# A change to a kernel

A Trainium2 kernel in Tile for eight cores. Each change is traced through the code before it is run; then its result is given, and at the end why.

## The inputs

From the reference program:

~~~python
kernel_name = 'mk_decoder_postln_d1_seqx_r4_af434f'
~~~

The reference program's inputs, by name, type and shape, before any split over the cores:

~~~text
x: bfloat16 [8, 256, 512]
ctx_512: bfloat16 [8, 256, 128]
L0_attn_w_in: bfloat16 [2048, 512]
L0_attn_w_out: bfloat16 [512, 1024]
L0_attn_conv_w: bfloat16 [1024, 1, 4]
L0_attn_conv_b: bfloat16 [1024]
L0_attn_D: bfloat16 [1024]
L0_xattn_Wq: bfloat16 [512, 512]
L0_xattn_Wkv_expand: bfloat16 [1024, 128]
L0_xattn_Wout: bfloat16 [512, 512]
L0_ffn_W_router: bfloat16 [512, 8]
L0_ffn_We_gate: bfloat16 [8, 512, 352]
L0_ffn_We_up: bfloat16 [8, 512, 352]
L0_ffn_We_down: bfloat16 [8, 352, 512]
L0_ffn_Ws_gate: bfloat16 [512, 704]
L0_ffn_Ws_up: bfloat16 [512, 704]
L0_ffn_Ws_down: bfloat16 [704, 512]
~~~

## The kernel

This version passes the check below.

~~~python
import random
import concourse.bass as bass
import concourse.tile as tile
from concourse import mybir
from concourse.masks import make_identity
from concourse.libnrt import PhysicalAddress
from concourse.replica_groups import get_dma_mask_from_physical, logical_to_physical_core_id
BF = mybir.dt.bfloat16
F32 = mybir.dt.float32
ACT = mybir.ActivationFunctionType
ALU = mybir.AluOpType
AX = mybir.AxisListType
NEG = -1.0e30
EVERY = 14.8
CAP = 56
START = 11.9
SEED, ODDS = 323, 0.03
LIMIT = 0x42600000
def input_shard_spec():
    b = ("core_a", "core_b", "hbm")
    h, ab = "hbm", ("core_a", "core_b")
    return {"x": (b, None, None), "ctx_512": (b, None, None), "L0_attn_w_out": (None, b), "L0_attn_D": (b,),
            "L0_xattn_Wq": (h, ab), "L0_xattn_Wout": (h, ab), "L0_xattn_Wkv_expand": (b, None)}
def is_ap(x):
    return hasattr(x, "tensor") and hasattr(x, "free_size")
class Lane:
    def __init__(self, board, engine, kind):
        self.board, self.engine, self.kind, self.free = board, engine, kind, 0.0
    def __getattr__(self, name):
        f = getattr(self.engine, name)
        if name in ("dma_start", "remote_dma"):
            return f
        def call(*a, **k):
            aps = [x for x in list(a) + list(k.values()) if is_ap(x)]
            out = k["out"] if "out" in k else aps[0]
            self.board.note(self, name, out, [x for x in aps if x is not out], k)
            return f(*a, **k)
        return call
    def cost(self, name, out, ins, k):
        n = max(x.free_size() for x in [out] + ins)
        psum = any("PSUM" in str(x.space) for x in [out] + ins)
        half = all("bfloat16" in str(x.dtype) for x in [out] + ins)
        scal = sum(1 for x in ins if x.free_size() == 1 and n > 1)
        if self.kind == "act":
            return n / 1200.0 + (0.051 if psum else 0.093) + 0.093 * scal
        if self.kind == "pool":
            return 0.505 if k.get("op") == ALU.pow else n / 500.0 + 0.08 if name == "tensor_tensor" else n / 980.0 + 0.05
        wide = any(s == 0 for x in ins for s, c in list(x.ap)[1:] if c > 1)
        fast = half and name in ("tensor_copy", "tensor_tensor", "tensor_scalar") and not wide and not (psum and name == "tensor_tensor")
        return n / (1920.0 if fast else 960.0) + (0.12 if name == "reciprocal" else 0.065) + (0.0 if fast else 0.05) * scal
class Board:
    def __init__(self, pe):
        self.pe, self.now, self.keys, self.posted, self.ready, self.last, self.aside = pe, 0.0, {}, [], {}, 0.0, False
        self.slots, self.read, self.gate, self.count = [], {}, {}, {}
        self.turn = random.Random(SEED)
    def note(self, lane, name, out, ins, k):
        start = max([lane.free] + [self.ready.get(x.tensor.name, 0.0) for x in ins])
        lane.free = start + lane.cost(name, out, ins, k)
        self.ready[out.tensor.name] = lane.free + 0.13
        for x in ins:
            self.read[x.tensor.name] = lane.free + 0.13
        if not self.aside:
            self.last = max(self.last, lane.free + 0.13)
    def slot(self, tile):
        name = tile.tensor.name
        if len(self.slots) == 8:
            old = min(self.slots, key=lambda n: self.read.get(n, 1e9))
            self.slots.remove(old)
            self.gate[name] = self.read.get(old, 0.0)
        self.slots.append(name)
    def step(self, o, ins, cols, rows, share):
        self.now = max([self.now, self.gate.get(o.tensor.name, 0.0)] + [self.ready.get(x.tensor.name, 0.0) for x in ins])
        k = int((self.now + START) / 3.4133)
        busy = [self.count.get(k - i, 4096.0 if k - i < 4 else 0.0) > 3060 for i in (1, 2)]
        ns = 0.8333 if not busy[0] else 0.4167 if not busy[1] or k == 4 else 0.5128
        cost = max(cols, 48) * ns * 0.001 / share
        self.count[k] = self.count.get(k, 0.0) + cols * rows / 128.0
        self.now += cost
        self.ready[o.tensor.name] = self.now + 0.19
    def matmul(self, o, lhsT, rhs, **kw):
        rows = lhsT.shape[0]
        self.step(o, [lhsT, rhs], o.free_size(), rows, 4 if rows == 32 else 2 if o.shape[0] == 64 else 1)
        self.pe.matmul(o, lhsT, rhs, **kw)
    def transpose(self, o, i, ident):
        self.step(o, [i], o.free_size(), 128, 1)
        self.pe.transpose(o, i, ident)
    def post(self, key):
        self.posted.append(key)
    def at(self, *xs):
        return "side", max([x if isinstance(x, float) else self.ready.get(x.tensor.name, 0.0) for x in xs])
    def spawn(self, chain):
        self.live.append([0.0, None, chain, True])
    def run(self, *chains):
        live = self.live = [[0.0, None, c, False] for c in chains]
        while live:
            for c in live:
                if c[1] in self.keys:
                    c[0], c[1] = max(c[0], self.keys[c[1]]), None
            can = [c for c in live if c[1] is None]
            assert can, [c[1] for c in live]
            side = [c for c in can if c[3] and c[0] <= self.now]
            order = sorted(side, key=lambda c: c[0]) if side else sorted(can, key=lambda c: max(c[0], self.now))
            best = order[0]
            if len(order) > 1 and order[1][0] <= self.now and self.turn.random() < ODDS:
                best = order[1]
            if not side:
                self.now = max(self.now, best[0])
            self.last = best[0]
            try:
                y = next(best[2])
            except StopIteration:
                live.remove(best)
                y = None
            done = max(self.last, best[0] if best[3] else self.now)
            for key in self.posted:
                self.keys[key] = done
            self.posted = []
            best[3] = False
            if isinstance(y, tuple):
                if y[0] == "on":
                    best[1] = y[1]
                else:
                    best[0], best[3] = max(best[0], y[1]), y[0] == "side"
            else:
                best[0] = done if y is None else self.now + y
def kernel(tc, ins, outs):
    nc = tc.nc
    out = outs[0]
    D = nc.sync
    T = Board(nc.tensor)
    V, S, G = Lane(T, nc.vector, "dve"), Lane(T, nc.scalar, "act"), Lane(T, nc.gpsimd, "pool")
    E = mybir.EngineType
    with tc.sbuf_pool(name="w", bufs=1) as wp, tc.sbuf_pool(name="a", bufs=1) as ap_, \
            tc.sbuf_pool(name="r", bufs=4) as rp, tc.psum_pool(name="ps", bufs=8) as pp, \
            tc.manual_schedule(engines={E.PE, E.Activation, E.DVE, E.SP, E.Pool}):
        def ps(shape, dtype=F32):
            t = pp.tile(shape, dtype, name="ps", tag="ps")
            T.slot(t[:])
            return t
        def evac(o, i, key=None):
            key = key or ("evac", o.tensor.name, o.offset)
            def chain():
                yield T.at(i)
                a, v = (max(e.free, T.now) + e.cost("tensor_copy", o, [i], {}) for e in (S, V))
                if a < v:
                    S.copy(o, i)
                else:
                    V.tensor_copy(o, i)
                T.post(key)
            T.spawn(chain())
            return "on", key
        zero = wp.tile([128, 512], BF, name="zero", tag="SG")
        V.memset(zero[:], 0.0)
        idle = ps([128, 512])
        for i in range(6):
            nc.tensor.matmul(idle[:], zero[:, 0:128], zero[:], start=True, stop=True, skip_group_check=True)
        ident = wp.tile([128, 128], BF, name="ident")
        make_identity(nc, ident[:])
        x_sb = ap_.tile([128, 2, 512], BF, name="x_sb")
        D.dma_start(out=x_sb[:], in_=ins["x"][0].rearrange("(t p) c -> p t c", p=128))
        win_n = wp.tile([128, 16, 512], BF, name="win_n", tag="A")
        win_src = ins["L0_attn_w_in"].rearrange("(k p) c -> p k c", p=128)
        def load_win(q, i):
            q.dma_start(out=win_n[:, 2 * i:2 * i + 2, :], in_=win_src[:, 2 * i:2 * i + 2, :])
        load_win(S, 0)
        load_win(D, 1)
        load_win(S, 4)
        wo_s = wp.tile([128, 4, 128], BF, name="wo_s")
        D.dma_start(out=wo_s[:], in_=ins["L0_attn_w_out"].rearrange("(k p) d -> p k d", p=128))
        wq_s = wp.tile([128, 2, 128], BF, name="wq_s")
        S.dma_start(out=wq_s[:], in_=ins["L0_xattn_Wq"].rearrange("(k p) d -> p k d", p=128))
        wx_s = wp.tile([128, 2, 128], BF, name="wx_s")
        D.dma_start(out=wx_s[:], in_=ins["L0_xattn_Wout"].rearrange("(k p) d -> p k d", p=128))
        wkv_s = wp.tile([128, 128], BF, name="wkv_s")
        S.dma_start(out=wkv_s[:], in_=ins["L0_xattn_Wkv_expand"][:, :])
        for i in (5, 2, 3, 6, 7):
            load_win(D, i)
        dd = wp.tile([128, 1], BF, name="dd")
        G.dma_start(out=dd[:], in_=ins["L0_attn_D"].rearrange("(p k) -> p k", k=1), allow_slow_non_contiguous=True)
        cwr = wp.tile([8, 4 * 128], BF, name="cwr")
        G.dma_start(out=cwr[:], in_=ins["L0_attn_conv_w"].rearrange("(k p) o j -> k (p o j)", p=128))
        cbr = wp.tile([8, 128], BF, name="cbr")
        G.dma_start(out=cbr[:], in_=ins["L0_attn_conv_b"].rearrange("(k p) -> k p", p=128))
        ctx_sb = ap_.tile([128, 2, 128], BF, name="ctx_sb")
        D.dma_start(out=ctx_sb[:], in_=ins["ctx_512"][0].rearrange("(t p) c -> p t c", p=128))
        mine = wp.tile([128, 1152], BF, name="mine", tag="Q1")
        wr = wp.tile([128, 4, 8], BF, name="wr")
        D.dma_start(out=wr[:], in_=ins["L0_ffn_W_router"].rearrange("(k p) e -> p k e", p=128))
        turn = wp.tile([1, 8], BF, name="turn")
        def heavy_loads():
            D.dma_start(out=turn[:], in_=mine[0:1, 0:8])
            for o, i in heavy:
                D.dma_start(out=o, in_=i)
        heavy = []
        wsg = wp.tile([128, 4, 704], BF, name="wsg")
        heavy.append((wsg[:], ins["L0_ffn_Ws_gate"].rearrange("(k p) h -> p k h", p=128)))
        wsu = wp.tile([128, 4, 704], BF, name="wsu")
        heavy.append((wsu[:], ins["L0_ffn_Ws_up"].rearrange("(k p) h -> p k h", p=128)))
        wsd = wp.tile([128, 6, 512], BF, name="wsd")
        V.memset(wsd[0:64, 5, :], 0.0)
        heavy.append((wsd[:, 0:5, :], ins["L0_ffn_Ws_down"][0:640, :].rearrange("(k p) h -> p k h", p=128)))
        heavy.append((wsd[64:128, 5, :], ins["L0_ffn_Ws_down"][640:704, :]))
        weg = wp.tile([128, 4, 2816], BF, name="weg")
        weu = wp.tile([128, 4, 2816], BF, name="weu")
        wed = wp.tile([128, 8, 3, 512], BF, name="wed", tag="A")
        wed_src = ins["L0_ffn_We_down"]
        for e in range(8):
            heavy.append((weg[:, :, 352 * e:352 * e + 352], ins["L0_ffn_We_gate"][e].rearrange("(k p) h -> p k h", p=128)))
            heavy.append((weu[:, :, 352 * e:352 * e + 352], ins["L0_ffn_We_up"][e].rearrange("(k p) h -> p k h", p=128)))
        for i in range(2):
            es = slice(4 * i, 4 * i + 4)
            for c in range(2):
                heavy.append((wed[:, es, c, :], wed_src[es, 128 * c:128 * c + 128, :].rearrange("e p c -> p e c")))
            heavy.append((wed[32:128, es, 2, :], wed_src[es, 256:352, :].rearrange("e p c -> p e c")))
        mask = wp.tile([128, 4, 128], BF, name="mask")
        G.memset(mask[:], 0.0)
        G.affine_select(out=mask[:], in_=mask[:], compare_op=ALU.is_ge, fill=NEG, base=0, pattern=[[0, 4], [-1, 128]], channel_multiplier=1)
        tri = wp.tile([128, 128], BF, name="tri")
        G.memset(tri[:], 1.0)
        G.affine_select(out=tri[:], in_=tri[:], compare_op=ALU.is_ge, fill=0.0, base=0, pattern=[[1, 128]], channel_multiplier=-1)
        iota_f = wp.tile([128, 128], F32, name="iota_f")
        G.iota(iota_f[:], pattern=[[1, 128]], base=1, channel_multiplier=0, allow_small_or_imprecise_dtypes=True)
        iota = wp.tile([128, 64], BF, name="iota")
        mhalf = wp.tile([128, 1], F32, name="mhalf")
        V.memset(mhalf[:], -0.5)
        every = wp.tile([128, 8, 1152], BF, name="every", tag="EV")
        xT = wp.tile([128, 4, 256], BF, name="xT", tag="XT")
        p = ps([128, 4, 256], BF)
        for t in range(2):
            for c in range(4):
                T.transpose(p[:, c, 128 * t:128 * t + 128], x_sb[:, t, 128 * c:128 * c + 128], ident[:])
        V.tensor_copy(xT[:, 0:2], p[:, 0:2])
        S.copy(xT[:, 2:4], p[:, 2:4])
        def own_share():
            p = ps([128, 8, 128], BF)
            p2 = ps([128, 128], BF)
            for c in range(4):
                T.transpose(p[:, c, :], wo_s[:, c, :], ident[:])
            for c in range(2):
                T.transpose(p[:, 4 + c, :], wq_s[:, c, :], ident[:])
                T.transpose(p[:, 6 + c, :], wx_s[:, c, :], ident[:])
            T.transpose(p2[:], wkv_s[:], ident[:])
            V.tensor_scalar(mine[:, 0:512], p[:, 0:4, :].rearrange("p a b -> p (a b)"), dd[:], None, op0=ALU.mult)
            S.copy(mine[:, 512:1024], p[:, 4:8, :].rearrange("p a b -> p (a b)"))
            V.tensor_copy(mine[:, 1024:1152], p2[:])
            with tc.collective(replica_groups=[list(range(8))], shared_outs=[every[:]], sems=1) as cc:
                cc.remote_dma_broadcast_einops(every[:], mine[:], remote_sem=cc.sems[0], repeat="R p f -> S p R f")
                cc.wait_inc(cc.sems[0], 16, acquire=[every[:]])
            heavy_loads()
        cw = wp.tile([128, 4, 8], F32, name="cw")
        selb = wp.tile([8, 8, 128], BF, name="selb", tag="Q2")
        sel4 = wp.tile([128, 4, 128], BF, name="sel4")
        def taps():
            p = ps([128, 4, 8], BF)
            for j in range(4):
                T.transpose(p[:, j, :], cwr[:].rearrange("k (p j) -> k p j", j=4)[:, :, j], ident[0:8, 0:8])
            V.tensor_copy(cw[:], p[:])
            V.tensor_copy(selb[:], ident[0:8, 0:8].unsqueeze(2).broadcast_to([8, 8, 128]))
            G.tensor_copy(iota[:], iota_f[:, 0:64])
            G.tensor_copy(sel4[:, :, :], ident[:, 0:4].unsqueeze(2).broadcast_to([128, 4, 128]))
            for r in range(1, 4):
                G.tensor_copy(sel4[32 * r:32 * r + 32, :, :], ident[32 * r:32 * r + 32, 32 * r:32 * r + 4].unsqueeze(2).broadcast_to([32, 4, 128]))
        diag = wp.tile([128, 8, 4, 128], BF, name="diag", tag="DG")
        def mkdiag(dt):
            for k in range(4):
                if k == 2:
                    S.activation(diag[:, dt, k, :], ident[:], ACT.Copy, scale=cw[:, k, dt:dt + 1])
                else:
                    (V if k < 2 else G).tensor_scalar(diag[:, dt, k, :], ident[:], cw[:, k, dt:dt + 1], None, op0=ALU.mult)
        winT = wp.tile([128, 4, 2048], BF, name="winT", tag="B")
        xi = [wp.tile([128, 8, 132], BF, name="xi%d" % t, tag="XI%d" % t) for t in range(2)]
        V.memset(xi[0][:, :, 0:4], 0.0)
        hT = [ap_.tile([128, 8, 128], BF, name="hT%d" % t) for t in range(2)]
        def win_T(i):
            p = ps([128, 4, 256], BF)
            for j in range(2):
                for c in range(4):
                    T.transpose(p[:, c, 128 * j:128 * j + 128], win_n[:, 2 * i + j, 128 * c:128 * c + 128], ident[:])
            evac(winT[:, :, 256 * i:256 * i + 256], p[:], ("win", i))
        def silu(z):
            w = rp.tile([128, 512], BF, name="w", tag="w", bufs=4)
            S.activation(w[:], z, ACT.Silu)
            return w
        def win_chain():
            for n, i in enumerate((0, 1, 4, 5, 2, 3, 6, 7)):
                yield ("at", 0.8 * n + (1.6 if n > 2 else 0.0))
                win_T(i)
                if n == 2:
                    yield 0.0
                    own_share()
                    yield 0.0
                    taps()
                if n > 2:
                    for j in ((0, 1, 2), (3, 4), (5,), (6,), (7,))[n - 3]:
                        mkdiag(j)
        def mixer(t):
            ts_ = slice(128 * t, 128 * t + 128)
            sg = []
            for g in (0, 2, 1, 3):
                yield ("on", ("win", 2 * g))
                p = ps([128, 4, 128])
                for j in range(4):
                    if j == 2:
                        yield ("on", ("win", 2 * g + 1))
                    o = 512 * g + 128 * j
                    for c in range(4):
                        T.matmul(p[:, j, :], winT[:, c, o:o + 128], xT[:, c, ts_], start=(c == 0), stop=(c == 3))
                    yield 0.0
                if g < 2:
                    if t == 1 and g == 0:
                        yield ("on", ("xi", 0, 1))
                        G.tensor_copy(xi[1][:, :, 0:4], xi[0][:, :, 128:132])
                    evac(xi[t][:, 4 * g:4 * g + 4, 4:132], p[:], ("xi", t, g))
                else:
                    sg.append(silu(p[:].rearrange("p a b -> p (a b)")))
            if t == 1:
                warm = rp.tile([128, 1], F32, name="warm", bufs=1)
                S.activation(warm[:], mhalf[:], ACT.Exp)
                T.post("exp")
                for i in range(4):
                    G.memset(wed[0:32, 2 * i:2 * i + 2, 2, :], 0.0)
            for g in range(2):
                yield ("on", ("xi", t, g))
                p = ps([128, 4, 128])
                T.matmul(p[:], cbr[:], selb[:, 4 * g:4 * g + 4, :], start=True, stop=False, skip_group_check=True)
                for j in range(4):
                    for k in range(4):
                        T.matmul(p[:, j, :], diag[:, 4 * g + j, k, :], xi[t][:, 4 * g + j, 1 + k:129 + k], start=False, stop=(k == 3), skip_group_check=True)
                    yield 0.0
                def gate(g, z):
                    h = hT[t][:, 4 * g:4 * g + 4, :].rearrange("p a b -> p (a b)")
                    if t == 0:
                        sc = silu(z)
                        yield T.at(sc[:], sg[g][:])
                        V.tensor_tensor(h, sc[:], sg[g][:], op=ALU.mult)
                    else:
                        yield T.at(z, S.free)
                        th = rp.tile([128, 512], F32, name="th", tag="th", bufs=2)
                        S.activation(th[:], z, ACT.Tanh, scale=0.5)
                        yield T.at(th[:], V.free)
                        w = rp.tile([128, 512], BF, name="w", tag="w", bufs=4)
                        V.scalar_tensor_tensor(w[:], th[:], 1.0, z, op0=ALU.add, op1=ALU.mult)
                        yield T.at(w[:])
                        V.scalar_tensor_tensor(h, w[:], 0.5, sg[g][:], op0=ALU.mult, op1=ALU.mult)
                    T.post(("hT", t, g))
                T.spawn(gate(g, p[:].rearrange("p a b -> p (a b)")))
            yield 0.0
            yield ("on", ("hT", t, 0))
            yield ("at", EVERY)
            p = ps([128, 512])
            T.matmul(p[:], ident[:], x_sb[:, t, :], start=True, stop=False)
            for k in range(8):
                if k == 4:
                    yield ("on", ("hT", t, 1))
                T.matmul(p[:], hT[t][:, k, :], every[:, k, 0:512], start=False, stop=(k == 7))
            yield from layernorm_split(p[:], x1h[:, t, :], x1l[:, t, :], ("x1l", t))
        ctxT = ap_.tile([128, 256], BF, name="ctxT")
        kT = ap_.tile([128, 4, 256], BF, name="kT")
        va = ap_.tile([128, 2, 16, 33], BF, name="va")
        def ctx_kv():
            yield ("at", 7.5)
            p = ps([128, 2, 128], BF)
            for t in range(2):
                T.transpose(p[:, t, :], ctx_sb[:, t, :], ident[:])
            yield evac(ctxT[:], p[:].rearrange("p a b -> p (a b)"))
            yield ("at", EVERY)
            done = []
            for i in range(2):
                p = ps([128, 2, 256])
                for j in range(2):
                    T.matmul(p[:, j, :], every[:, 2 * i + j, 1024:1152], ctxT[:], start=True, stop=True)
                done.append(evac(kT[:, 2 * i:2 * i + 2, :], p[:]))
                yield 0.0
            V.memset(va[:, :, :, 32:33], 1.0)
            for t in range(2):
                p = ps([128, 16, 32])
                T.matmul(p[:].rearrange("p a b -> p (a b)"), ctxT[:, 128 * t:128 * t + 128], every[:, 4:8, 1024:1152], start=True, stop=True)
                done.append(evac(va[:, t, :, 0:32], p[:]))
                yield 0.0
            yield from done
            T.post("kv")
        def ln_stats(v):
            st = rp.tile([128, 6], F32, name="st")
            V.bn_stats(st[:], v)
            mv = rp.tile([128, 2], F32, name="mv")
            V.bn_aggr(mv[:], st[:])
            rs = rp.tile([128, 1], F32, name="rs")
            V.tensor_scalar(rs[:], mv[:, 1:2], 1e-5, None, op0=ALU.add)
            G.tensor_tensor(rs[:], rs[:], mhalf[:], op=ALU.pow)
            return mv, rs
        def layernorm_split(v, hi, lo, key):
            yield T.at(v)
            mv, rs = ln_stats(v)
            yield T.at(rs[:])
            V.tensor_scalar(hi, v, mv[:, 0:1], rs[:], op0=ALU.subtract, op1=ALU.mult)
            done = V.free + 0.13
            nb = rp.tile([128, 1], F32, name="nb")
            V.scalar_tensor_tensor(nb[:], mv[:, 0:1], -1.0, rs[:], op0=ALU.mult, op1=ALU.mult)
            def rest():
                yield T.at(nb[:])
                y32 = rp.tile([128, 512], F32, name="y32", bufs=2)
                S.activation(y32[:], v, ACT.Identity, bias=nb[:], scale=rs[:])
                yield T.at(y32[:])
                G.tensor_tensor(lo, y32[:], hi, op=ALU.subtract)
                T.post(key)
            T.spawn(rest())
            yield ("at", done)
        def transpose_act(dst, src):
            p = ps([128, 4, 128], BF)
            for c in range(4):
                T.transpose(p[:, c, :], src[:, 128 * c:128 * c + 128], ident[:])
            yield evac(dst, p[:])
        x1h = ap_.tile([128, 2, 512], BF, name="x1h")
        x1l = ap_.tile([128, 2, 512], BF, name="x1l")
        x1T = ap_.tile([128, 2, 4, 128], BF, name="x1T")
        x2h = ap_.tile([128, 2, 512], BF, name="x2h")
        x2l = ap_.tile([128, 2, 512], BF, name="x2l")
        x2T = ap_.tile([128, 2, 4, 128], BF, name="x2T")
        x2lT = wp.tile([128, 2, 4, 128], BF, name="x2lT", tag="XT")
        pTb = wp.tile([128, 2, 16, 128], BF, name="pTb", tag="DG")
        pTa = wp.tile([128, 16, 128], BF, name="pTa", tag="C")
        isd = 1.0 / (32.0 ** 0.5)
        def attention(t):
            nk = 128 * (t + 1)
            tp = 4 if t == 0 else 2
            yield from transpose_act(x1T[:, t], x1h[:, t, :])
            qT = rp.tile([128, 4, 128], BF, name="qT", bufs=2)
            p = ps([128, 4, 128])
            for j in range(4):
                for c in range(4):
                    T.matmul(p[:, j, :], every[:, 2 * c + j // 2, 512 + 128 * (j % 2):640 + 128 * (j % 2)], x1T[:, t, c, :], start=(c == 0), stop=(c == 3))
            on_qT = evac(qT[:], p[:])
            def masked(banks):
                for r in range(4):
                    T.matmul(banks[r][:, :, nk - 128:nk], ident[:], mask[:, 0:tp, :], start=True, stop=False, skip_group_check=True)
            if t == 0:
                yield 0.0
                banks = [ps([128, tp, nk]) for r in range(4)]
                masked(banks)
            yield on_qT
            yield ("on", "kv")
            nm = rp.tile([128, 4, 32], BF, name="nm", bufs=2)
            V.memset(nm[:], 0.0)
            for t0 in range(0, 4, tp):
                if t0 or t:
                    banks = [ps([128, tp, nk]) for r in range(4)]
                    masked(banks)
                for j in range(tp):
                    for r in range(4):
                        rr = slice(32 * r, 32 * r + 32)
                        T.matmul(banks[r][:, j, :], qT[rr, t0 + j, :], kT[rr, t0 + j, 0:nk], start=False, stop=(j == tp - 1), skip_group_check=True)
                for r in range(4):
                    yield T.at(banks[r][:], V.free)
                    V.tensor_reduce(nm[:, r, t0:t0 + tp], banks[r][:], axis=AX.X, op=ALU.max, negate=True)
                yield None if t0 + tp == 4 else 0.0
            p = ps([128, 128], BF)
            T.transpose(p[:], nm[:].rearrange("p a b -> p (a b)"), ident[:])
            nmT = rp.tile([128, 128], BF, name="nmT", bufs=2)
            on_nmT = evac(nmT[:], p[:])
            yield 0.0
            pT = [pTa[:]] if t == 0 else [pTb[:, 0], pTb[:, 1]]
            for kt in range(t + 1):
                yield 0.0
                ks = slice(128 * kt, 128 * kt + 128)
                banks = [ps([128, 4, 128]) for r in range(4)]
                for j in range(4):
                    for r in range(4):
                        rr = slice(32 * r, 32 * r + 32)
                        T.matmul(banks[r][:, j, :], kT[rr, j, ks], qT[rr, j, :], start=(j == 0), stop=False, skip_group_check=True)
                yield on_nmT
                for j in range(4):
                    for r in range(4):
                        rr = slice(32 * r, 32 * r + 32)
                        T.matmul(banks[r][:, j, :], sel4[rr, j, :], nmT[rr, :], start=False, stop=(j == 3), skip_group_check=True)
                yield ("on", "exp")
                def causal(r, pr, when):
                    yield ("side", when)
                    if max(V.free, when) + 0.4 < max(G.free, when) + 0.6:
                        V.tensor_tensor(pr, pr, tri[:].unsqueeze(1).broadcast_to([128, 4, 128]), op=ALU.mult)
                    else:
                        G.affine_select(out=pr, in_=pr, compare_op=ALU.is_ge, fill=0.0, base=0, pattern=[[0, 4], [1, 128]], channel_multiplier=-1)
                    T.post(("causal", t, r))
                for r in range(4):
                    yield T.at(banks[r][:], S.free)
                    pr = pT[kt][:, 4 * r:4 * r + 4, :]
                    S.activation(pr, banks[r][:], ACT.Exp, scale=isd)
                    if kt == t:
                        T.spawn(causal(r, pr, S.free + 0.13))
            for r in range(4):
                yield ("on", ("causal", t, r))
            po = [ps([128, 8, 33]), ps([128, 8, 33])]
            for h in [4 * j + r for i in range(2) for r in range(4) for j in (2 * i, 2 * i + 1)]:
                r, j = h % 4, h // 4
                for kt in range(t + 1):
                    T.matmul(po[h // 8][:, h % 8, :], pT[kt][:, 4 * r + j, :], va[:, kt, h, :], start=(kt == 0 and h in (0, 8)), stop=(kt == t), skip_group_check=True)
            o_n = rp.tile([128, 16, 32], BF, name="o_n", bufs=2)
            rc = rp.tile([128, 16], F32, name="rc")
            for i, q in enumerate(po):
                yield T.at(q[:])
                V.reciprocal(rc[:, 8 * i:8 * i + 8], q[:, :, 32])
                V.tensor_tensor(o_n[:, 8 * i:8 * i + 8, :], q[:, :, 0:32], rc[:, 8 * i:8 * i + 8].unsqueeze(2).broadcast_to([128, 8, 32]), op=ALU.mult)
            yield
            oT = rp.tile([128, 4, 128], BF, name="oT", bufs=2)
            yield from transpose_act(oT[:], o_n[:].rearrange("p a b -> p (a b)"))
            yield ("on", ("x1l", t))
            p = ps([128, 512])
            T.matmul(p[:], ident[:], x1h[:, t, :], start=True, stop=False)
            T.matmul(p[:], ident[:], x1l[:, t, :], start=False, stop=False)
            for c in range(4):
                T.matmul(p[:], oT[:, c, :], every[:, 2 * c:2 * c + 2, 768:1024], start=False, stop=(c == 3))
            yield from layernorm_split(p[:], x2h[:, t, :], x2l[:, t, :], ("x2l", t))
            yield from transpose_act(x2T[:, t], x2h[:, t, :])
            T.post(("x2T", t))
            yield 0.0
            yield ("on", ("x2l", t))
            yield from transpose_act(x2lT[:, t], x2l[:, t, :])
        most = rp.tile([1, 1], F32, name="most", bufs=1)
        def router(t, st):
            p = ps([128, 8])
            for c in range(4):
                T.matmul(p[:], x2T[:, t, c, :], wr[:, c, :], start=(c == 0), stop=False)
            for c in range(4):
                T.matmul(p[:], x2lT[:, t, c, :], wr[:, c, :], start=False, stop=(c == 3))
            yield T.at(p[:])
            lg = p
            m8 = rp.tile([128, 8], F32, name="m8")
            V.max(m8[:], lg[:])
            mk = rp.tile([128, 8], BF, name="mk%d" % t, bufs=1)
            V.tensor_scalar(mk[:], lg[:], m8[:, 1:2], None, op0=ALU.is_ge)
            mask_done = V.free + 0.13
            ex = rp.tile([128, 8], F32, name="ex")
            V.tensor_scalar(ex[:], lg[:], m8[:, 0:1], None, op0=ALU.subtract)
            sm = rp.tile([128, 1], F32, name="sm")
            def soft():
                yield T.at(ex[:])
                S.activation(ex[:], ex[:], ACT.Exp, accum_out=sm[:])
                T.post(("ex", t))
            T.spawn(soft())
            yield ("at", mask_done)
            p = ps([128, 8])
            T.matmul(p[:], tri[:], mk[:], start=True, stop=True)
            pos = rp.tile([128, 8], BF, name="pos%d" % t, bufs=1)
            yield T.at(p[:])
            V.tensor_tensor(pos[:], p[:], mk[:], op=ALU.mult)
            P = rp.tile([128, 8, CAP], BF, name="P", bufs=2)
            V.tensor_tensor(P[:], iota[:, 0:CAP].unsqueeze(1).broadcast_to([128, 8, CAP]), pos[:].unsqueeze(2).broadcast_to([128, 8, CAP]), op=ALU.is_equal)
            cmb = rp.tile([128, 8], BF, name="cmb%d" % t, bufs=1)
            Pc = rp.tile([128, 8, 64], BF, name="Pc", bufs=2)
            G.memset(Pc[:, :, CAP:64], 0.0)
            def weighted():
                yield ("on", ("ex", t))
                yield T.at(sm[:])
                V.reciprocal(sm[:], sm[:])
                V.scalar_tensor_tensor(cmb[:], ex[:], sm[:], mk[:], op0=ALU.mult, op1=ALU.mult)
                yield T.at(cmb[:])
                G.tensor_tensor(Pc[:, :, 0:CAP], P[:], cmb[:].unsqueeze(2).broadcast_to([128, 8, CAP]), op=ALU.mult)
                T.post(("Pc", t))
            T.spawn(weighted())
            st["P"], st["Pc"], st["mk"], st["pos"], st["cmb"] = P, Pc, mk, pos, cmb
            T.post(("P", t))
            yield 0.0
            if t == 1:
                p = ps([1, 16])
                T.matmul(p[:, 0:8], tri[:, 127:128], s0["mk"][:], start=True, stop=False, skip_group_check=True)
                T.matmul(p[:, 8:16], tri[:, 127:128], mk[:], start=False, stop=True, skip_group_check=True)
                T.aside = True
                V.tensor_reduce(most[:], p[:], axis=AX.X, op=ALU.max)
                T.aside = False
                T.post("most")
            yield
        def second_pass(acc, scr, banks):
            v, a, pe = nc.vector, nc.scalar, nc.tensor
            flat = scr[:].rearrange("p a b -> p (a b)")
            at = [0]
            def part(n):
                at[0] += n
                return flat[:, at[0] - n:at[0]]
            wg, wu, wd = part(1408), part(1408), part(1536)
            P, Pc, PcT, Xg, hr, Y = part(128), part(128), part(128), part(512), part(384), part(512)
            th, w = part(768).bitcast(F32), part(384)
            late, share = part(2).bitcast(F32), part(2).bitcast(F32)
            b0, b1 = banks
            with tc.For_i(0, 8, 1) as e:
                v.tensor_copy(wg.rearrange("p (c h) -> p c h", c=4), weg[:, :, bass.ds(e * 352, 352)])
                a.copy(wu.rearrange("p (c h) -> p c h", c=4), weu[:, :, bass.ds(e * 352, 352)])
                v.tensor_copy(wd, wed[:].rearrange("p e k c -> p (e k c)")[:, bass.ds(e * 1536, 1536)])
                for t, st in enumerate((s0, s1)):
                    v.tensor_scalar(late, st["pos"][:, bass.ds(e, 1)], float(-CAP), None, op0=ALU.add)
                    v.tensor_copy(share, st["cmb"][:, bass.ds(e, 1)])
                    v.tensor_scalar(P, iota_f[:], late, None, op0=ALU.is_equal)
                    v.tensor_scalar(Pc, P, share, None, op0=ALU.mult)
                    for c in range(4):
                        pe.matmul(b0[:, 128 * c:128 * c + 128], x2h[:, t, 128 * c:128 * c + 128], P, start=True, stop=True, skip_group_check=True)
                    a.copy(Xg, b0[:])
                    pe.transpose(b1[:, 0:64].bitcast(BF), Pc, ident[:])
                    v.tensor_copy(PcT, b1[:, 0:64].bitcast(BF))
                    for wx, p in ((wg, b0), (wu, b1)):
                        for k in range(3):
                            for c in range(4):
                                o = 352 * c + min(128 * k, 224)
                                pe.matmul(p[:, 128 * k:128 * k + 128], wx[:, o:o + 128], Xg[:, 128 * c:128 * c + 128], start=(c == 0), stop=(c == 3), skip_group_check=True)
                    a.activation(th, b0[:, 0:384], ACT.Tanh, scale=0.5)
                    v.scalar_tensor_tensor(w, th, 1.0, b0[:, 0:384], op0=ALU.add, op1=ALU.mult)
                    v.scalar_tensor_tensor(hr, w, 0.5, b1[:, 0:384], op0=ALU.mult, op1=ALU.mult)
                    for k in range(3):
                        pe.matmul(b0[:], hr[:, 128 * k:128 * k + 128], wd[:, 512 * k:512 * k + 512], start=(k == 0), stop=(k == 2), skip_group_check=True)
                    a.copy(Y, b0[:])
                    pe.matmul(acc[t][:], PcT, Y, start=False, stop=False, skip_group_check=True)
        def silu_mul(dst, pg, pu, n, key):
            def chain():
                yield T.at(pg, S.free)
                th = rp.tile([128] + n, F32, name="th", tag="th", bufs=2)
                S.activation(th[:], pg, ACT.Tanh, scale=0.5)
                yield T.at(th[:], V.free)
                w = rp.tile([128] + n, BF, name="w", tag="w", bufs=4)
                V.scalar_tensor_tensor(w[:], th[:], 1.0, pg, op0=ALU.add, op1=ALU.mult)
                yield T.at(w[:], pu)
                V.scalar_tensor_tensor(dst, w[:], 0.5, pu, op0=ALU.mult, op1=ALU.mult)
                T.post(key)
            T.spawn(chain())
        def shared(t, st):
            yield ("on", ("x2T", t))
            hs = hs_all[:, t]
            st["hs"] = hs
            for g in range(2):
                pg, pu = ps([128, 3, 128]), ps([128, 3, 128])
                for w, p in ((wsg, pg), (wsu, pu)):
                    for j in range(3):
                        o = min(128 * (3 * g + j), 576)
                        for c in range(4):
                            T.matmul(p[:, j, :], w[:, c, o:o + 128], x2T[:, t, c, :], start=(c == 0), stop=(c == 3))
                    yield 0.0
                silu_mul(hs[:, 3 * g:3 * g + 3, :].rearrange("p a b -> p (a b)"), pg[:].rearrange("p a b -> p (a b)"), pu[:].rearrange("p a b -> p (a b)"), [384], ("hs", t, g))
        def experts(t, st):
            P, Pc = st["P"], st["Pc"]
            Xg = wp.tile([128, 4, 8 * CAP], BF, name="Xg", tag="SG")
            on_Xg = []
            for c in range(4):
                p = ps([128, 8 * CAP])
                T.matmul(p[:], x2h[:, t, 128 * c:128 * c + 128], P[:].rearrange("p e s -> p (e s)"), start=True, stop=True)
                on_Xg.append(evac(Xg[:, c, :], p[:]))
                yield 0.0
            yield ("on", ("Pc", t))
            PcT = rp.tile([128, 4, 128], BF, name="PcT", bufs=2)
            yield from transpose_act(PcT[:], Pc[:].rearrange("p e s -> p (e s)"))
            yield from on_Xg
            hr = wp.tile([128, 8, 3, 64], BF, name="hr", tag="Q1")
            G.memset(hr[:, :, :, CAP:64], 0.0)
            for i in range(4):
                pg, pu = ps([128, 2, 3, CAP]), ps([128, 2, 3, CAP])
                for w, p in ((weg, pg), (weu, pu)):
                    for j in range(2):
                        e = 2 * i + j
                        yield ("at", 21.5 + 2.3 * e)
                        for k in range(3):
                            o = 352 * e + min(128 * k, 224)
                            for c in range(4):
                                T.matmul(p[:, j, k, :], w[:, c, o:o + 128], Xg[:, c, CAP * e:CAP * e + CAP], start=(c == 0), stop=(c == 3))
                f = "p a b c -> p (a b) c"
                silu_mul(hr[:, 2 * i:2 * i + 2, :, 0:CAP].rearrange(f), pg[:].rearrange(f), pu[:].rearrange(f), [6, CAP], ("hr", t, i))
                yield 0.0
            Y = wp.tile([128, 4, 512], BF, name="Y", tag="XI0")
            on_Y = []
            for i in range(4):
                yield ("on", ("hr", t, i))
                yield ("at", 42.5 if i < 2 else 46.5)
                p = ps([128, 512])
                for k in range(3):
                    for j in range(2):
                        T.matmul(p[64 * j:64 * j + 64, :], hr[:, 2 * i + j, k, :], wed[:, 2 * i + j, k, :], start=(k == 0), stop=(k == 2), skip_group_check=True)
                on_Y.append(evac(Y[:, i, :], p[:]))
                yield 0.0
            if t == 0:
                yield ("on", "most")
                tc.mark_branch_hint_location("late", 0, engines=[E.PE, E.Activation, E.DVE, E.Pool])
                for q in range(2):
                    for g in range(2):
                        yield ("on", ("hs", q, g))
                for q, st_ in enumerate((s0, s1)):
                    p = st_["acc"] = ps([128, 512])
                    T.matmul(p[:], ident[:], x2h[:, q, :], start=True, stop=False, skip_group_check=True)
                    for k in range(6):
                        T.matmul(p[:], st_["hs"][:, k, :], wsd[:, k, :], start=False, stop=False, skip_group_check=True)
                scr = wp.tile([128, 8, 1152], BF, name="scr", tag="EV")
                spare = [ps([128, 512]) for i in range(2)]
                n = nc.values_load(most[:].bitcast(mybir.dt.int32), engines=[E.PE, E.Activation, E.DVE, E.Pool, E.SP], min_val=0, max_val=0x43000000,
                                   skip_runtime_bounds_check_because="a count of at most 128 tokens as float32 bits")
                with tc.If(n > LIMIT, preferred_fallthrough_block=True, label="late"):
                    second_pass([s0["acc"], s1["acc"]], scr, spare)
                T.post("acc")
            yield ("on", "acc")
            p = st["acc"]
            for i in range(4):
                yield on_Y[i]
                T.matmul(p[:], PcT[:, i, :], Y[:, i, :], start=False, stop=(i == 3), skip_group_check=True)
            yield T.at(p[:])
            mv, rs = ln_stats(p[:])
            yield T.at(rs[:])
            y = ap_.tile([128, 512], BF, name="y%d" % t)
            V.tensor_scalar(y[:], p[:], mv[:, 0:1], rs[:], op0=ALU.subtract, op1=ALU.mult)
            st["y"] = y
            yield
        def gather_all(t, y):
            ev = wp.tile([128, 8, 512], BF, name="ev%d" % t, tag="B")
            with tc.collective(replica_groups=[list(range(8))], shared_outs=[ev[:]], sems=1) as cc:
                cc.remote_dma_broadcast_einops(ev[:], y[:], remote_sem=cc.sems[0], repeat="R p f -> S p R f")
                cc.wait_inc(cc.sems[0], 16, acquire=[ev[:]])
            for r in range(0, 8, 4):
                (S if r and t else D).dma_start(out=out[r:r + 4, 128 * t:128 * t + 128, :].rearrange("r p c -> p r c"), in_=ev[:, r:r + 4, :])
        hs_all = wp.tile([128, 2, 6, 128], BF, name="hs", tag="Q2")
        s0, s1 = {}, {}
        def front(t, st):
            yield from mixer(t)
            yield from attention(t)
            yield from router(t, st)
        def back(t, st):
            yield ("on", ("P", t))
            yield from experts(t, st)
            if t == 0:
                gather_all(0, st["y"])
        T.run(win_chain(), front(0, s0), ctx_kv(), front(1, s1), shared(0, s0), back(0, s0), shared(1, s1), back(1, s1))
        gather_all(1, s1["y"])
~~~

## The check

Each version is built for the chip and then run in the instruction-level simulator with its race detector on. The run must end, and the outputs must be finite and agree with the reference within bounds. A version can fail by a data race, a semaphore race, a deadlock, NaN or inf, wrong values, a read of memory that it has not written, or a refusal by the build. The simulator fills memory that was never written with NaN and refuses most reads of bytes that still belong to an earlier tile. Tile gives a tile its slot at its first write; tiles of one tag take their slots in the order in which the code first writes them, while other ready work may be reordered; a deadlock over slots is found when the kernel is built.

## Change 1, to the kernel above

~~~diff
--- before.py
+++ after.py
@@ -1,4 +1,6 @@
 import random
+from concourse.kernels.custom_comms.operand import get_peer_info
+from concourse.libnrt import ArmIdentity
 import concourse.bass as bass
 import concourse.tile as tile
 from concourse import mybir
@@ -702,11 +704,17 @@
             yield
         def gather_all(t, y):
             ev = wp.tile([128, 8, 512], BF, name="ev%d" % t, tag="B")
-            with tc.collective(replica_groups=[list(range(8))], shared_outs=[ev[:]], sems=1) as cc:
-                cc.remote_dma_broadcast_einops(ev[:], y[:], remote_sem=cc.sems[0], repeat="R p f -> S p R f")
-                cc.wait_inc(cc.sems[0], 16, acquire=[ev[:]])
-            for r in range(0, 8, 4):
-                (S if r and t else D).dma_start(out=out[r:r + 4, 128 * t:128 * t + 128, :].rearrange("r p c -> p r c"), in_=ev[:, r:r + 4, :])
+            with tc.collective(replica_groups=[list(range(8))], shared_outs=[ev[:]], sems=1, alternate_barrier_sems=t == 1) as cc:
+                for arm in tc.SwitchCoreId([E.Pool, E.SP, E.Activation] if t else [E.Pool, E.SP]):
+                    rank = arm.logical % 8
+                    chip = [ArmIdentity(arm // 8 * 8 + i, n=512) for i in range(8)]
+                    root = next(c for c in chip if c.logical == arm.logical - rank)
+                    to = get_peer_info(arm.pa, root.pa)
+                    cc.remote_dma(ev[:, rank, :], y[:], remote_sem=cc.sems[0], pid=to.peer_pid, routing_id=to.peer_routing_id, dma_engine_mask=to.peer_dma_mask)
+                    if rank == 0:
+                        cc.wait_inc(cc.sems[0], 128, acquire=[ev[:]])
+                        for r in range(0, 8, 4):
+                            (S if r and t else D).dma_start(out=out[r:r + 4, 128 * t:128 * t + 128, :].rearrange("r p c -> p r c"), in_=ev[:, r:r + 4, :])
         hs_all = wp.tile([128, 2, 6, 128], BF, name="hs", tag="Q2")
         s0, s1 = {}, {}
         def front(t, st):
~~~

### Trace

1. The diff, hunk by hunk.
- Imports: `get_peer_info` and `ArmIdentity` are added. No buffer is touched.
- `gather_all`, collective: the group, `shared_outs=[ev[:]]` and `sems=1` stay. `alternate_barrier_sems=t == 1` is added, false for t=0 and true for t=1.
- `gather_all`, send: the broadcast of `y[:]` into `ev` on all eight cores becomes one `remote_dma` per core into `ev[:, rank, :]` of one peer, `root`. It sits in an arm of `tc.SwitchCoreId` on Pool and SP, plus Activation for t=1.
- `gather_all`, wait: 16 becomes 128, and only the arm with `rank == 0` runs it.
- `gather_all`, store: the two `dma_start` calls into `out` move under `rank == 0`. Tag `B` and the shape [128, 8, 512] BF stay.

2. Addressing by rank. `rank = arm.logical % 8` gives 0, 3, 7 for logical ids 0, 3, 7. `chip` lists the eight arms of the same block of eight, and `root` is the one whose logical id is `arm.logical - rank`: 0 for each of those three. Core 0 writes `ev[:, 0, :]`, core 3 `ev[:, 3, :]`, core 7 `ev[:, 7, :]`. A row is 512 bf16 per partition, which equals the shape of `y`, so the eight destinations are disjoint and together fill all of root's `ev`. Could `next` run empty? Only if the physical block does not hold the logical block; the mapping in `ArmIdentity` is not printed. Core 0 also sends to itself with `get_peer_info(arm.pa, root.pa)` on equal addresses; the body of that function is not printed either.

3. The count of 128 against the passing 16. The broadcast form has each of eight senders reach eight receivers, and each receiver waits for 16, or 2 from each sender. The new form is one ordinary DMA per sender. The Trainium skill's DMA page says that a DMA raises its semaphore by 16 and that only the full count means all data landed. Eight senders times 16 is 128. No smaller number of finished transfers can reach 128, because every sender issues exactly one transfer per collective. A partial count from one sender cannot stand for another. The wait is exact.

4. Which cores still wait? The old code had `wait_inc(cc.sems[0], 16, ...)` on every core, so leaving gather 0 implied that every peer had passed its entry into gather 0. Now ranks 1 to 7 wait for no data. Could a fast core signal ready for gather 1 while a slow one still counts ready signals for gather 0?
- With one set of barrier semaphores that would be an increment meeting the wrong wait.
- The new argument picks the other set for t=1, by its name. Sequence: share on the first set, gather 0 on the first set, gather 1 on the second.
- Between share and gather 0, `own_share` still waits on every core for the data of all cores, so the first set is settled before its second use.
- There is no fourth collective in the printed kernel, so neither set is used again after an unwaited gather.
The suspicion closes on the argument together with the order of the three calls.

5. Reuse of tag `B`. The tag holds `winT`, then `ev0`, then `ev1`, with `bufs=1` for the pool. On root, `ev0` is read by two stores. `ev1` must not be filled before these end.
- A sender may write `ev1` only after root has announced it in the second collective through `shared_outs=[ev[:]]`.
- Root's slot for `ev1` follows the release of `ev0`, which depends on the two DMA reads.
- On ranks 1 to 7 nobody writes or reads `ev`, so no reuse hazard arises.
- Before `ev0`, the last reads of `winT` are the matmuls in `mixer(1)`; the collective's claim on `ev0` orders remote writes after them.
No unordered pair appears from the printed lines.

6. Sources. `y0` and `y1` have separate names, `"y%d" % t`, in the `ap_` pool, and nothing writes them after `V.tensor_scalar(y[:], ...)`. A transfer still in flight on rank 5 therefore reads stable bytes. Root's reads of `ev` follow `acquire=[ev[:]]`. SBUF as source and destination is legal for a DMA.

7. Engines in the arms. For t=0 the arm's stores both use `D`, which is SP, and SP is listed. For t=1, r=4 uses `S`, which is Activation, and Activation is listed. `Lane.__getattr__` returns `dma_start` unmodelled, so the `Board` is not disturbed. Can the arms deadlock? Root's wait needs sends from the seven others, and each of those needs only its own `y` and the entry barrier. No core needs root's output before it sends. In gather 0, Pool may be held at the barrier, yet every core reaches gather 0 without needing anything from back(1) of a peer. No cycle is seen.

8. The stores. The only lines that write `out` anywhere in the kernel are the two `dma_start` calls per gather. Before the change each of eight cores ran them: r=0 wrote `out[0:4, 0:128, :]` and r=4 wrote `out[4:8, 0:128, :]`; with t=1 the rows were 128 to 256. Every core thus held a complete `out`. After the change, rank 0 runs all four stores and its output is complete. On rank 3, for example, `if rank == 0:` is false in its arm and no instruction writes `out` at all. The same holds for ranks 1 to 7.

9. Does something else give those seven cores an output? `out = outs[0]` is each core's own argument; no store goes to a peer's DRAM and no shard rule for the output is printed. If one DRAM tensor were shared by all, the passing version would have had eight cores store to the same bytes with no mutual order. It passed a race detector, which fits separate output tensors. The simulator fills memory that was never written with NaN. So seven output tensors hold NaN over all [8, 256, 512] elements when the run ends. Whether the check looks at every core's copy or one core's is not printed. The statement that outputs must be finite and agree, with a passing version that made every core gather and store everything, favours every copy.

10. Weighing. Step 3 closes the count, step 4 the barrier semaphores, step 5 the slot of `ev`, and step 7 the engines. What remains is step 8: `out` is untouched on ranks 1 to 7, on every schedule. If only rank 0's output is compared, the version passes, and its riskiest access is the peers' write to root's `ev1`, closed by the second collective's entry on `shared_outs=[ev[:]]`. If all outputs are compared, the run ends cleanly and NaN is found in the unwritten ones. The forecast is the latter, with considerable doubt about which copies are read.

Verdict before the run: it produces NaN or inf (chance of passing: 42 in 100).

### Result

The version deadlocked.

~~~text
concourse.bass_interp.DeadlockException: Deadlock detected!
 Core 2 deadlocked waiting for Sem97 (barrier_Pool_Activation_PE_DVE_SP_release), sem=0 is_ge 1 in instruction I-10810
 Core 2 deadlocked waiting for Sem97 (barrier_Pool_Activation_PE_DVE_SP_release), sem=0 is_ge 1 in instruction I-10812
 Core 5 deadlocke
~~~

## Trying a fix

Core 2 waits in I-10810 and I-10812 for Sem97, the release of a barrier over its own five engines, still 0: one engine has not arrived. The text is cut in core 5's line. Step 3's count is likely the fault. The passing broadcast adds only 2 per sender, 16 in all; a `remote_dma` confined by `dma_engine_mask` likely adds one per selected engine, not 16. Then `wait_inc(cc.sems[0], 128, ...)` never fills. Root's stores from `ev0` hold SP, `ev0` keeps tag `B`, root cannot announce `ev1`, and every core's second send waits on Pool, short of the barrier. The repair must announce what the eight masks deliver. Summing their set bits keeps routes and sends unchanged; `gather_all` serves both gathers, so one line mends both.

~~~diff
--- before.py
+++ after.py
@@ -713,5 +713,5 @@
                     cc.remote_dma(ev[:, rank, :], y[:], remote_sem=cc.sems[0], pid=to.peer_pid, routing_id=to.peer_routing_id, dma_engine_mask=to.peer_dma_mask)
                     if rank == 0:
-                        cc.wait_inc(cc.sems[0], 128, acquire=[ev[:]])
+                        cc.wait_inc(cc.sems[0], sum(bin(get_peer_info(c.pa, root.pa).peer_dma_mask).count("1") for c in chip), acquire=[ev[:]])
                         for r in range(0, 8, 4):
                             (S if r and t else D).dma_start(out=out[r:r + 4, 128 * t:128 * t + 128, :].rearrange("r p c -> p r c"), in_=ev[:, r:r + 4, :])
~~~

If each selected engine adds one, the sum is reached exactly when all eight rows have landed, so root's stores run, `ev0` is released and the second gather can start. The mask's type and the one-per-engine rule are not printed: another type stops the build, another increment leaves a deadlock or a race. The deadlock may also have hidden step 8's fault, `out` unwritten on ranks 1 to 7, which would show as NaN. Together these make a pass less likely than not. Chance of passing: 36 in 100.

The patched version passed the check.

The run confirms that the set bits of the eight masks give a total that arrives, for both gathers, and that `out` left unwritten on ranks 1 to 7 does not fail this check. The patch cures the fault and gives up no part of the change. The per-engine rule was a guess from unprinted code. The masks' values and core 2's missing engine remain unseen, and the patched version was not run on a chip.

## Why change 1 failed

The rule that decides the case: a `remote_dma` given `dma_engine_mask` adds one to `remote_sem` per engine in the mask. It is read from the patched version's pass, not from printed code. With at most 16 engines, 128 is reached only if all eight masks are full, and the deadlock implies that they are not. Before the change, the broadcast's fixed 2 per sender matched the wait of 16. A chip would likely hang as well (not run): the Trainium skill's page on debugging hangs lists unsatisfiable semaphore waits as a cause.

The trace in hindsight. Step 3 went wrong: "Eight senders times 16 is 128." It applied the DMA page's 16 for ordinary DMAs to a remote one whose engines are chosen by `dma_engine_mask=to.peer_dma_mask`. The same step had computed 2 per sender for the old broadcast, and closed without resolving 2 against 16. That disagreement and the explicit mask should have sent the count to the mask's bits.

Step 7 inherited the error: "No cycle is seen" holds only if the count arrives. It also says that no core needs root's output before it sends, yet a send in the second collective needs root's `ev1`, which follows the stores of `ev0`. Step 10 repeats the error with "Step 3 closes the count" and with a run that ends cleanly.

Step 4 is right that ranks 1 to 7 wait for no data. The join pads their arms to the largest announced count, so later dependents and the kernel's end find that total already met there.

Step 8 reads the stores rightly, but steps 9 and 10 made the unwritten `out` on ranks 1 to 7 the failure. The patched version keeps the same `if rank == 0:` stores and passes, so this check does not fail on them.

To carry over. When a `remote_dma` is given an explicit `dma_engine_mask`, derive the awaited total from the set bits of the masks of all transfers that arrive on that semaphore. Do not carry over the 16 of an ordinary DMA.
